# Gated cross-attention, then six layers of windowed attention and gated feed-forward

A Trainium2 kernel in raw Bass, and a series of changes to it. Each change is traced through the code, then its result is given.

A first loop over 16 batches runs a gated cross-attention and stores its result in `x1_dram`. Six layers follow, with `X0` and `X1` holding the two 128-channel halves of the activations: an attention phase interleaves the steps of one batch with the projections of the next in the order of `BATCH_STEPS`, and a feed-forward phase works on four tiles of 512 tokens. Weights arrive in 15 pieces a layer through two slots of `raw`; ACT writes a rounded high part, DVE the remainder, and `three` multiplies the parts in three passes. Every engine runs its own program, ordered by semaphores whose counts only grow, and `barrier` closes each phase for the tensor, ACT, DVE and pool engines. A last loop combines the result with `x1_dram` under a gate and stores `out`.

## The inputs

The reference program's inputs, by name, type and shape:

~~~text
x: float32 [16, 128, 256]
ctx_1024: float32 [16, 128, 256]
mask_BxSxS2_bf0: bool [16, 128, 128]
g_xattn: float32 [1]
g_ffn: float32 [1]
L0_xattn_Wq: float32 [256, 256]
L0_xattn_bq: float32 [256]
L0_xattn_Wk: float32 [256, 256]
L0_xattn_bk: float32 [256]
L0_xattn_Wv: float32 [256, 256]
L0_xattn_bv: float32 [256]
L0_xattn_Wo: float32 [256, 256]
L0_xattn_bo: float32 [256]
L0_ffn_Wqkv: float32 [6, 256, 3072]
L0_ffn_q_scale: float32 [6, 64]
L0_ffn_k_scale: float32 [6, 64]
L0_ffn_Wo: float32 [6, 1024, 256]
L0_ffn_ln_g: float32 [6, 256]
L0_ffn_ln_b: float32 [6, 256]
L0_ffn_W1: float32 [6, 256, 1364]
L0_ffn_b1: float32 [6, 1364]
L0_ffn_W2: float32 [6, 682, 256]
L0_ffn_b2: float32 [6, 256]
~~~

## The kernel

This version passes the check below. Parts that the changes do not touch are left out, as marked.

~~~python
from contextlib import ExitStack
import numpy as np
import concourse.bass as bass
from concourse import mybir
P = 128
ALU = mybir.AluOpType
ACT = mybir.ActivationFunctionType
F32 = mybir.dt.float32
F32R = mybir.dt.float32r
BF16 = mybir.dt.bfloat16
U8 = mybir.dt.uint8
AX_X = mybir.AxisListType.X
BATCH, SEQ, DIM = 16, 128, 256
KC = DIM // P
XH, XD = 16, 16
XPAD = 32
DEPTH, HEADS, DH = 6, 16, 64
WINDOW = 64
INNER = HEADS * DH
OC = INNER // P
FF = DIM * 4 * 2 // 3
FULL = FF // P
REST = FF - FULL * P
GATE0 = 64
HALF = DH // 2
CH = 512
HPC = CH // DH
GROUP = 4
TOK = 4 * SEQ
VA = DH + 1
XVA = XD + 1
NEG_MASK = -1e30
NEG_INF = -1e18
XW_LOADS = 16
XLINKS = 15
VECTORS = 9
BATCH_STEPS = [("S", 0), ("S", 1), ("A", 0), ("T", 0), ("A", 1), ("V", 0), ("B", 0), ("T", 1), ("S", 2),
               ("B", 1), ("V", 1), ("S", 3), ("A", 2), ("O", 0), ("T", 2), ("A", 3), ("V", 2), ("T", 3),
               ("B", 2), ("A", 4), ("V", 3), ("A", 5), ("B", 3), ("O", 1)]
FIRST_STEPS = [("A", 0), ("A", 1), ("B", 0), ("A", 2), ("B", 1), ("A", 3), ("A", 4), ("B", 2), ("A", 5), ("B", 3)]
QK_CHUNKS = [0, 1, 3, 4]
V_CHUNKS = [2, 5]
FFN_STEPS = [("U", 0), ("U", 1), ("D", 0), ("U", 2), ("M", 0), ("D", 1), ("U", 3), ("R", 0), ("D", 2),
             ("U", 4), ("N", 0), ("D", 3), ("U", 5), ("D", 4), ("D", 5), ("N", 1)]
def build(nc, x, ctx_1024, mask, g_xattn, g_ffn, Wq, bq, Wk, bk, Wv, bv, Wo, bo,
          Wqkv, q_scale, k_scale, Wout, ln_g, ln_b, W1, b1, W2, b2, rope, band, eye, out):
    with ExitStack() as stack:
        def sb(name, shape, dt=F32):
            return stack.enter_context(nc.sbuf_tensor(name, shape, dt))
        def sem(name):
            return stack.enter_context(nc.semaphore(name))
        bank = [stack.enter_context(nc.psum_tensor(f"bank{i}", [P, CH], F32)) for i in range(8)]
        X0 = sb("X0", [P, BATCH, SEQ])
        X1 = sb("X1", [P, BATCH, SEQ + 1])
        wqkv = sb("wqkv", [P, 2, KC, 3 * INNER], F32R)
        wout = sb("wout", [P, 2, OC, DIM], F32R)
        w1 = sb("w1", [P, 2, KC, 2 * FULL + 1, P], F32R)
        w2 = sb("w2", [P, 2, FULL + 1, DIM], F32R)
        parts = sb("parts", [P, 2 * OC * 2 * SEQ], F32R)
        xs = sb("xs", [P, 2, KC, SEQ], F32R)
        oT = parts[:, :].rearrange("p (s c t) -> p s c t", s=2, c=OC)
        xn_parts = parts[:, 0:2 * KC * TOK].rearrange("p (s c t) -> p s c t", s=2, c=KC)
        h_parts = parts[:, 2 * KC * TOK:].rearrange("p (b s t) -> p b s t", b=2, s=2)
        ident = sb("ident", [P, P])
        ident_bf = sb("ident_bf", [P, P], BF16)
        band_f = sb("band_f", [P, P])
        band_bf = sb("band_bf", [P, P], BF16)
        rope_t = sb("rope_t", [P, 4, DH])
        qk_scale = sb("qk_scale", [P, 2, DH])
        rope_q = sb("rope_q", [P, 2, 2, DH])
        inv_dim = sb("inv_dim", [P, P])
        ones = sb("ones", [P, XH])
        ln_gb = sb("ln_gb", [P, 2, KC])
        b1_t = sb("b1_t", [P, 2 * FULL + 1])
        b2_t = sb("b2_t", [P, KC])
        gates = sb("gates", [P, 4])
        half = sb("half", [P, 16])
        work = sb("work", [P, 12032])
        offset = [0]
        def part(n):
            a = offset[0]
            offset[0] += n
            assert offset[0] <= work.shape[1], offset[0]
            return work[:, a:a + n]
        raw = part(2 * 1024).rearrange("p (b n) -> p b n", b=2)
        after_raw = offset[0]
        m1 = part(2 * CH).rearrange("p (b n) -> p b n", b=2)
        m2 = part(2 * CH).rearrange("p (b n) -> p b n", b=2)
# ... lines 89 to 132 left out
        x1_dram = nc.dram_tensor("x_after_xattn", (BATCH, SEQ, DIM), F32, kind="Internal").ap()
# ... lines 134 to 137 left out
        x1_out = sem("x1_stored")
        phase_done = sem("phase_done")
        consts_act, half_ok, v_ones = sem("constants_made"), sem("exponents_ready"), sem("ones_beside_values")
        chain, xvar_ready, xrstd, xn_made = sem("xattn_chain"), sem("xattn_variance"), sem("xattn_rstd"), sem("xattn_normalised")
# ... lines 142 to 173 left out
        def barrier(eng, phase):
            eng.drain().then_inc(phase_done, 1)
            eng.wait_ge(phase_done, phase * 4 + 4)
        def attn_pieces(layer):
            r = Wqkv[layer].rearrange("(c p) n -> c p n", p=P)
            o = Wout[layer].rearrange("(c p) n -> p c n", p=P)
            for c in range(KC):
                for n in range(0, 3 * INNER, 1024):
                    yield P, r[c, :, n:n + 1024], [(0, 1024, lambda s, c=c, n=n: wqkv[:, s, c, n:n + 1024])]
            for c in range(0, OC, 4):
                yield P, o[:, c:c + 4, :], [(0, 1024, lambda s, c=c: wout[:, s, c:c + 4, :].rearrange("p c n -> p (c n)"))]
        def ffn_pieces(layer):
            r = W1[layer].rearrange("(c p) n -> c p n", p=P)
            d = W2[layer]
            for c in range(KC):
                for a in range(2):
                    g0 = GATE0 if a else 0
                    yield P, r[c, :, a * FF:(a + 1) * FF], [
                        (0, FULL * P, lambda s, c=c, a=a: w1[:, s, c, a * FULL:(a + 1) * FULL, :].rearrange("p m n -> p (m n)")),
                        (FULL * P, FF, lambda s, c=c, g0=g0: w1[:, s, c, 2 * FULL, g0:g0 + REST])]
            full = d[0:FULL * P, :].rearrange("(c p) n -> p c n", p=P)
            for c, n in ((0, 4), (4, 1)):
                yield P, full[:, c:c + n, :], [(0, n * DIM, lambda s, c=c, n=n: w2[:, s, c:c + n, :].rearrange("p c n -> p (c n)"))]
            yield REST, d[FULL * P:FF, :], [(0, DIM, lambda s: w2[0:REST, s, FULL, :])]
        ATTN_N, FFN_N = KC * 3 + OC // 4, KC * 2 + 3
        PIECES = ATTN_N + FFN_N
        def load_pieces(sp, pieces, base):
            for i, (rows, src, _) in enumerate(pieces):
                sp.wait_ge(raw_lo, base + i - 1 if i else base)
                n = 1
                for w in src.shape[1:]:
                    n *= w
                dst = raw[0:rows, i % 2, 0:n]
                if len(src.shape) == 3:
                    dst = dst.rearrange("p (c n) -> p c n", c=src.shape[1])
                sp.dma_start(dst, src).then_inc(raw_in[i % 2], 16)
        def raw_count(layer, kind, i):
            per = [(ATTN_N + 1) // 2 + (FFN_N + 1) // 2, ATTN_N // 2 + FFN_N // 2][i % 2]
            before = 0 if kind == 0 else [(ATTN_N + 1) // 2, ATTN_N // 2][i % 2]
            return (layer * per + (before + i // 2 + 1)) * 16
        def high_parts(act, pieces, layer, kind):
            for i, (rows, _, dests) in enumerate(pieces):
                act.wait_ge(raw_in[i % 2], raw_count(layer, kind, i))
                for k, (a, b, dst) in enumerate(dests):
                    ins = nc.scalar.copy(dst(0), raw[0:rows, i % 2, a:b])
                ins.then_inc(raw_hi, 1)
        def low_parts(dve, pieces, layer, kind):
            base = layer * PIECES + (ATTN_N if kind else 0)
            for i, (rows, _, dests) in enumerate(pieces):
                dve.wait_ge(raw_hi, base + i + 1)
                dve.wait_ge(raw_in[i % 2], raw_count(layer, kind, i))
                for k, (a, b, dst) in enumerate(dests):
                    ins = nc.vector.tensor_tensor(dst(1), raw[0:rows, i % 2, a:b], dst(0).bitcast(F32), ALU.subtract)
                ins.then_inc(raw_lo, 1)
        def three(pe, out_ap, lhs, rhs, first, last):
            pe.matmul(out_ap, lhs(0), rhs(0), start=first, stop=False)
            pe.matmul(out_ap, lhs(0), rhs(1), start=False, stop=False)
            return pe.matmul(out_ap, lhs(1), rhs(0), start=False, stop=last)
        def heads_of(u):
            return [HPC * (u // 2) + 2 * i + u % 2 for i in range(GROUP)]
        block = stack.enter_context(nc.Block())
        @block.sync
        def _(sp):
            for dst, src in ((ident, eye), (band_f, band)):
                sp.dma_start(dst[:, :], src).then_inc(loaded, 16)
            sp.dma_start(rope_t[:, :, :], rope).then_inc(loaded, 16)
            sp.dma_start(gates[:, 0:1], g_xattn.rearrange("(o n) -> o n", o=1).to_broadcast([P, 1])).then_inc(loaded, 16)
            sp.dma_start(gates[:, 1:2], g_ffn.rearrange("(o n) -> o n", o=1).to_broadcast([P, 1])).then_inc(loaded, 16)
            sp.wait_ge(consts, 1)
            for dst, src, c in ((xwq, Wq, 0), (xwk, Wk, 0), (xwq, Wq, 1), (xwk, Wk, 1)):
                sp.dma_start(dst[:, c, :, 0:XD], src[c * P:(c + 1) * P, :].rearrange("p (h d) -> p h d", h=XH)).then_inc(xw_loaded, 16)
            sp.dma_start(xwv, Wv.rearrange("(c p) n -> p c n", p=P)).then_inc(xw_loaded, 16)
            sp.dma_start(xwo, Wo.rearrange("(c p) n -> p c n", p=P)).then_inc(xw_loaded, 16)
            for a, b in ((0, bq), (1, bk)):
                for j in range(4):
                    sp.dma_start(bqk[32 * j:32 * j + XD, a, :], b.rearrange("(c j d) -> j d c", j=4, d=XD)[j],
                                 allow_slow_non_contiguous=True).then_inc(xw_loaded, 16)
            for a, b in ((0, bv), (1, bo)):
                sp.dma_start(bvo[:, a, :], b.rearrange("(o n) -> o n", o=1).to_broadcast([P, DIM])).then_inc(xw_loaded, 16)
            with sp.Fori(0, BATCH) as b:
                sp.wait_ge(x1_made, b)
                sp.wait_ge(mask_made, b)
                sp.wait_ge(ctx_mm, b)
                sp.dma_start(xin, x[b]).then_inc(x_in, 16)
                sp.dma_start(cin, ctx_1024[b]).then_inc(x_in, 16)
                sp.dma_start(mask8[:, :], mask[b]).then_inc(x_in, 16)
                sp.wait_ge(x1_made, b + 1)
                sp.dma_start(x1_dram[b], x1).then_inc(x1_out, 16)
            sp.wait_ge(x1_out, BATCH * 16)
            load_pieces(sp, list(attn_pieces(0)), 0)
            with sp.Fori(0, DEPTH) as layer:
                after = sp.snap((layer + 1) % DEPTH)
                ffn_base = sp.snap(layer * PIECES + ATTN_N)
                attn_base = sp.snap(layer * PIECES + PIECES)
                sp.wait_ge(phase_done, layer * 8 + 4)
                sp.dma_start(qk_scale[:, 0, :], q_scale[bass.ds(layer, 1), :].to_broadcast([P, DH])).then_inc(vec_in, 16)
                sp.dma_start(qk_scale[:, 1, :], k_scale[bass.ds(layer, 1), :].to_broadcast([P, DH])).then_inc(vec_in, 16)
                for a, b in ((0, ln_g), (1, ln_b)):
                    sp.dma_start(ln_gb[:, a, :], b[layer].rearrange("(c p) -> p c", p=P), allow_slow_non_contiguous=True).then_inc(vec_in, 16)
                sp.dma_start(b2_t[:, :], b2[layer].rearrange("(c p) -> p c", p=P), allow_slow_non_contiguous=True).then_inc(vec_in, 16)
                for a in range(2):
                    v = b1[layer][a * FF:(a + 1) * FF]
                    sp.dma_start(b1_t[:, a * FULL:(a + 1) * FULL], v[0:FULL * P].rearrange("(c p) -> p c", p=P),
                                 allow_slow_non_contiguous=True).then_inc(vec_in, 16)
                    sp.dma_start(b1_t[a * GATE0:a * GATE0 + REST, 2 * FULL:2 * FULL + 1],
                                 v[FULL * P:FF].rearrange("(p o) -> p o", o=1), allow_slow_non_contiguous=True).then_inc(vec_in, 16)
                load_pieces(sp, list(ffn_pieces(layer)), ffn_base)
                load_pieces(sp, list(attn_pieces(after)), attn_base)
            sp.wait_ge(phase_done, DEPTH * 8 + 4)
            with sp.Fori(0, BATCH) as b:
                sp.wait_ge(fin_ok, b)
                sp.dma_start(xin, x1_dram[b]).then_inc(fin_in, 16)
                sp.wait_ge(fin_ok, b + 1)
                sp.dma_start(out[b], x1).then_inc(fin_out, 16)
            sp.wait_ge(fin_out, BATCH * 16)
        @block.tensor
        def _(pe):
            pe.wait_ge(consts, 1)
            pe.wait_ge(consts_act, 1)
            pe.wait_ge(xw_loaded, XW_LOADS * 16)
            pe.wait_ge(loaded, 80)
            with pe.Fori(0, BATCH) as b:
                pe.wait_ge(x_in, b * 48 + 48)
                pe.wait_ge(xo_norm, b * 4)
                for c in range(KC):
                    ins = pe.transpose(bank[0][:, c * P:(c + 1) * P], cin[:, c * P:(c + 1) * P], ident[:, :])
                ins.then_inc(ctx_mm, 1)
                pe.wait_ge(xn_made, b * 2 + 1)
                pe.wait_ge(xoT_copied, b)
                for c in range(KC):
                    ins = pe.transpose(bank[1][:, c * P:(c + 1) * P], xnorm[:, c * P:(c + 1) * P], ident[:, :])
                ins.then_inc(xnT_mm, 1)
                pe.wait_ge(xT_copied, b * 2 + 1)
                pe.wait_ge(x1_made, b)
                for j in range(4):
                    for c in range(KC):
                        ins = pe.matmul(bank[2][:, j * P:(j + 1) * P], xwk[:, c, 4 * j:4 * j + 4, :],
                                        tT[:, 1, c, :], start=(c == 0), stop=(c == KC - 1))
                ins.then_inc(xk_mm, 1)
                pe.wait_ge(x_stored, b)
                for c in range(KC):
                    ins = pe.matmul(bank[3][:, 0:DIM], tT[:, 1, c, :], xwv[:, c, :], start=(c == 0), stop=(c == KC - 1))
                ins.then_inc(xv_mm, 1)
                pe.wait_ge(xT_copied, b * 2 + 2)
                for j in range(4):
                    for c in range(KC):
                        ins = pe.matmul(bank[4][:, j * P:(j + 1) * P], xwq[:, c, 4 * j:4 * j + 4, :],
                                        tT[:, 0, c, :], start=(c == 0), stop=(c == KC - 1))
                ins.then_inc(xq_mm, 1)
                def scores(j):
                    pe.wait_ge(xs_sub, b * 4 + max(0, j - 1))
                    pe.matmul(bank[5 + j % 2][:, :], ident_bf[:, :], maskf[:, None, :].to_broadcast([P, GROUP, SEQ]),
                              start=True, stop=True)
                    for i in range(GROUP):
                        r = slice(XPAD * j, XPAD * j + XD)
                        ins = pe.matmul(bank[5 + j % 2][:, i * P:(i + 1) * P], xqk[r, 0, i, :], xqk[r, 1, i, :],
                                        start=False, stop=True, skip_group_check=True)
                    ins.then_inc(xs_mm, 1)
                pe.wait_ge(mask_made, b + 1)
# ... lines 333 to 362 left out
            def a_step(c, gb):
                if c == 0:
                    pe.wait_ge(xs_ready, gb + 1)
                if c == 0:
                    pe.wait_ge(rotated, gb * 4)
                elif c == 1:
                    pe.wait_ge(v_copied, gb * 2)
                elif c in (2, 3, 5):
                    done = {2: 1, 3: 2, 5: 3}[c]
                    pe.wait_ge(rotated, gb * 4 + done)
                else:
                    pe.wait_ge(v_copied, gb * 2 + 1)
                col = (c % 3) * INNER + (c // 3) * CH
                for k in range(KC):
                    ins = three(pe, bank[c % 2][:, :], lambda s: xs[:, s, k, :],
                                lambda s: wqkv[:, s, k, col:col + CH], k == 0, k == KC - 1)
                ins.then_inc(qkv_mm, 1)
            def b_step(n, gb):
                pe.wait_ge(qk_ready, gb * 4 + n + 1)
                pe.wait_ge(b_copied, gb * 4 + n)
                for j in range(4):
                    ins = pe.transpose(bank[4][:, j * P:(j + 1) * P], qkr[:, n % 2, j * P:(j + 1) * P], ident[:, :])
                ins.then_inc(b_mm, 1)
# ... lines 386 to 408 left out
            def v_step(u, gb):
                pe.wait_ge(t_copied, gb * 4 + u + 1)
                pe.wait_ge(v_copied, gb * 2 + 1 + u // 2)
                pe.wait_ge(o_norm, gb * 4 + u)
                for i, h in enumerate(heads_of(u)):
                    ins = pe.matmul(bank[6][:, i * VA:(i + 1) * VA], probsT[:, u % 2, i * P:(i + 1) * P], vals[:, h, :],
                                    start=True, stop=True)
                ins.then_inc(v_mm, 1)
            def o_step(j, gb):
                pe.wait_ge(o_norm, gb * 4 + 2 * j + 2)
                pe.wait_ge(t_copied, gb * 4 + 2 * j + 2)
                for i in range(4):
                    h = HPC * j + 2 * i
                    ins = pe.transpose(bank[5][:, i * P:(i + 1) * P], outs[:, h:h + 2, :], ident[:, :])
                ins.then_inc(o_mm, 1)
            def w_step(gp):
                pe.wait_ge(o_lo, gp * 4 + 4)
                pe.wait_ge(x_added, gp)
                for m in range(KC):
                    for c in range(OC):
                        ins = three(pe, bank[7][:, m * 2 * SEQ:(m + 1) * 2 * SEQ], lambda s: wout[:, s, c, m * P:(m + 1) * P],
                                    lambda s: oT[:, s, c, :], c == 0, c == OC - 1)
                ins.then_inc(w_mm, 1)
            def attend(gb, nxt):
                for kind, n in BATCH_STEPS:
                    if kind in "AB":
                        if nxt is not None:
                            (a_step if kind == "A" else b_step)(n, nxt)
                    else:
                        {"S": s_step, "T": t_step, "V": v_step, "O": o_step}[kind](n, gb)
            def m_step(k, gt, t):
                pe.wait_ge(xn_ok, gt)
                pe.matmul(bank[6][:, :], inv_dim[:, :], X0[:, bass.ds(t * 4, 4), :], start=True, stop=False)
                pe.matmul(bank[6][:, :], inv_dim[:, :], X1[:, bass.ds(t * 4, 4), 0:SEQ], start=False, stop=True).then_inc(mean_mm, 1)
# ... lines 443 to 459 left out
            def u_step(m, gt):
                if m == 0:
                    pe.wait_ge(xn_lo, gt + 1)
                pe.wait_ge(h_ok, gt * 6 + max(0, m - 1))
                for a in range(2 if m < FULL else 1):
                    rows = P if m < FULL else GATE0 + REST
                    for c in range(KC):
                        ins = three(pe, bank[2 * (m % 2) + a][0:rows, :], lambda s: w1[:, s, c, a * FULL + m if m < FULL else 2 * FULL, 0:rows],
                                    lambda s: xn_parts[:, s, c, :], c == 0, c == KC - 1)
                ins.then_inc(u_mm, 1)
            def d_step(m, gt):
                pe.wait_ge(h_lo, gt * 6 + m + 1)
                if m == 0:
                    pe.wait_ge(f_added, gt)
                rows = P if m < FULL else REST
                for o in range(KC):
                    ins = three(pe, bank[4 + o][:, :], lambda s: w2[0:rows, s, m, o * P:(o + 1) * P],
                                lambda s: h_parts[0:rows, m % 2, s, :], m == 0, m == FULL)
                ins.then_inc(d_mm, 1)
            def feed(gt, nxt, t):
                for kind, n in FFN_STEPS:
                    if kind in "UD":
                        {"U": u_step, "D": d_step}[kind](n, gt)
                    elif nxt is not None:
                        {"M": m_step, "R": r_step, "N": n_step}[kind](n, nxt, t + 1)
            with pe.Fori(0, DEPTH) as layer:
                pe.wait_ge(raw_lo, layer * PIECES + ATTN_N)
                for kind, n in FIRST_STEPS:
                    (a_step if kind == "A" else b_step)(n, layer * BATCH)
                with pe.Fori(0, BATCH // 2 - 1) as pair:
                    gb = layer * BATCH + pair * 2
                    attend(gb, gb + 1)
# ... lines 492 to 497 left out
                barrier(pe, layer * 2 + 1)
                pe.wait_ge(raw_lo, layer * PIECES + PIECES)
                for kind, n in FFN_STEPS:
                    if kind in "MRN":
                        {"M": m_step, "R": r_step, "N": n_step}[kind](n, layer * 4, 0)
                with pe.Fori(0, 3) as t:
                    feed(layer * 4 + t, layer * 4 + t + 1, t)
                feed(layer * 4 + 3, None, 3)
                barrier(pe, layer * 2 + 2)
            with pe.Fori(0, BATCH) as b:
                pe.wait_ge(fin_copied, b + 1)
                for c in range(KC):
# ... lines 510 to 512 left out
        def _(act):
# ... lines 514 to 518 left out
            act.wait_ge(consts, 1)
            with act.Fori(0, BATCH) as b:
                act.wait_ge(ctx_mm, b + 1)
                act.wait_ge(xq_mm, b)
# ... lines 523 to 542 left out
            def a_step(c, gb):
                act.wait_ge(qkv_mm, gb * 6 + c + 1)
                src = bank[c % 2]
                if c in V_CHUNKS:
                    j = V_CHUNKS.index(c)
                    dst = vals[:, HPC * j:HPC * (j + 1), 0:DH]
                    nc.scalar.copy(dst, src[:, :].rearrange("p (h d) -> p h d", h=HPC)).then_inc(v_copied, 1)
                else:
                    n = QK_CHUNKS.index(c)
                    act.wait_ge(norms, gb * 4 + n)
                    nc.scalar.square(sq[:, :], src[:, :]).then_inc(squared, 1)
            def b_step(n, gb):
                act.wait_ge(b_mm, gb * 4 + n + 1)
                nc.scalar.copy(qkT[:, n, :], bank[4][:, :]).then_inc(b_copied, 1)
            def s_step(u, gb):
                act.wait_ge(s_sub, gb * 4 + u + 1)
                nc.scalar.activation(probs[:, u % 2, :], probs[:, u % 2, :], ACT.Exp, scale=8.0).then_inc(s_exp, 1)
            def t_step(u, gb):
                act.wait_ge(t_mm, gb * 4 + u + 1)
                act.wait_ge(v_mm, gb * 4 + max(0, u - 1))
                nc.scalar.copy(probsT[:, u % 2, :], bank[5][:, :]).then_inc(t_copied, 1)
            def o_step(j, gb, half_):
                act.wait_ge(o_mm, gb * 2 + j + 1)
                dst = oT[:, 0, 4 * j:4 * j + 4, half_ * SEQ:(half_ + 1) * SEQ]
                nc.scalar.copy(dst, bank[5][:, :].rearrange("p (c t) -> p c t", c=4)).then_inc(o_hi, 1)
# ... lines 568 to 594 left out
            def u_step(m, gt):
                act.wait_ge(u_mm, gt * 6 + m + 1)
                act.wait_ge(h_ok, gt * 6 + max(0, m - 1))
                if m < FULL:
                    ins = nc.scalar.activation(gelu[:, m % 2, :], bank[2 * (m % 2) + 1][:, :], ACT.Gelu,
                                               bias=b1_t[:, FULL + m:FULL + m + 1])
                else:
                    r = slice(GATE0, GATE0 + REST)
                    ins = nc.scalar.activation(gelu[0:REST, m % 2, :], bank[2 * (m % 2)][r, :], ACT.Gelu,
                                               bias=b1_t[r, 2 * FULL:2 * FULL + 1])
                ins.then_inc(gelu_ok, 1)
            def h_high(m, gt):
                rows = P if m < FULL else REST
                act.wait_ge(h_ok, gt * 6 + m + 1)
                act.wait_ge(d_mm, gt * 6 + max(0, m - 1))
                nc.scalar.copy(h_parts[0:rows, m % 2, 0, :], hf[0:rows, m % 2, :]).then_inc(h_hi, 1)
            def feed(gt, nxt):
                for kind, n in FFN_STEPS:
                    if kind == "U":
                        u_step(n, gt)
                        h_high(n, gt)
                    elif kind != "D" and nxt is not None:
                        ln_steps(kind, n, nxt)
            high_parts(act, list(attn_pieces(0)), 0, 0)
            with act.Fori(0, DEPTH) as layer:
                for kind, n in FIRST_STEPS:
                    (a_step if kind == "A" else b_step)(n, layer * BATCH)
                high_parts(act, list(ffn_pieces(0)), layer, 1)
                with act.Fori(0, BATCH // 2 - 1) as pair:
                    gb = layer * BATCH + pair * 2
                    gp = layer * (BATCH // 2) + pair
                    attend(gb, gb + 1, 0, gp)
                    attend(gb + 1, gb + 2, 1, gp)
                gb = layer * BATCH + BATCH - 2
                gp = layer * (BATCH // 2) + BATCH // 2 - 1
                attend(gb, gb + 1, 0, gp)
                attend(gb + 1, None, 1, gp)
                barrier(act, layer * 2 + 1)
                act.wait_ge(vec_in, (layer + 1) * VECTORS * 16)
                for kind, n in FFN_STEPS:
                    if kind in "MRN":
                        ln_steps(kind, n, layer * 4)
                high_parts(act, list(attn_pieces(0)), layer + 1, 0)
                with act.Fori(0, 3) as t:
                    feed(layer * 4 + t, layer * 4 + t + 1)
                feed(layer * 4 + 3, None)
                barrier(act, layer * 2 + 2)
        @block.vector
        def _(dve):
            nc.vector.memset(work[:, :], 0.0).then_inc(cleared, 1)
            dve.wait_ge(cleared, 1)
            nc.vector.memset(inv_dim[:, :], 1.0 / DIM)
            nc.vector.memset(X1[:, :, 0:1], 0.0)
            nc.vector.memset(b1_t[:, :], 0.0)
            nc.vector.memset(w1[:, :, :, 2 * FULL, REST:GATE0].bitcast(F32), 0.0)
            nc.vector.memset(xv[:, :, XD:XVA], 1.0).then_inc(consts, 1)
            dve.wait_ge(consts_act, 1)
            dve.wait_ge(xw_loaded, XW_LOADS * 16)
            dve.wait_ge(consts, 1)
            with dve.Fori(0, BATCH) as b:
                count = [0]
                def link(ins):
                    count[0] += 1
                    ins.then_inc(chain, 1)
                    dve.wait_ge(chain, b * XLINKS + count[0])
                def layernorm(src, k):
                    link(nc.vector.tensor_reduce(mv[:, 0:1], src, AX_X, ALU.add))
                    link(nc.vector.tensor_scalar(mv[:, 0:1], mv[:, 0:1], 1.0 / DIM, None, ALU.mult))
                    link(nc.vector.tensor_scalar(xcent, src, mv[:, 0:1], None, ALU.subtract))
                    nc.vector.tensor_tensor_reduce(out=xnorm, in0=xcent, in1=xcent, scale=1.0 / DIM, scalar=1e-5,
                                                   op0=ALU.mult, op1=ALU.add, accum_out=mv[:, 1:2]).then_inc(xvar_ready, 1)
                    dve.wait_ge(xrstd, b * 2 + k + 1)
                    nc.vector.tensor_scalar(xnorm, xcent, xr[:, 0:1], None, ALU.mult).then_inc(xn_made, 1)
                dve.wait_ge(x_in, b * 48 + 48)
                dve.wait_ge(x_mm, b)
                layernorm(xin, 0)
                dve.wait_ge(xs_mm, b * 4)
                nc.vector.tensor_scalar(maskf[:, :], mask8[:, :], NEG_INF, None, ALU.mult).then_inc(mask_made, 1)
                dve.wait_ge(xv_mm, b + 1)
                dve.wait_ge(xpv_mm, b * 4)
                nc.vector.tensor_tensor(xv[:, :, 0:XD], bank[3][:, 0:DIM].rearrange("p (h d) -> p h d", h=XH),
                                        bvo[:, 0, :].rearrange("p (h d) -> p h d", h=XH), ALU.add).then_inc(xv_ready, 1)
                def subtract_max(j):
                    dve.wait_ge(xs_mm, b * 4 + j + 1)
                    s3 = bank[5 + j % 2][:, :].rearrange("p (h t) -> p h t", h=GROUP)
                    link(nc.vector.tensor_reduce(xmax[:, j], s3, AX_X, ALU.max))
                    dve.wait_ge(xt_mm, b * 4 + max(0, j - 1))
                    nc.vector.tensor_tensor(xp[:, j % 2, :].rearrange("p (h t) -> p h t", h=GROUP), s3,
                                            xmax[:, j, :, None].to_broadcast([P, GROUP, SEQ]), ALU.subtract).then_inc(xs_sub, 1)
                subtract_max(0)
                for j in range(4):
                    if j < 3:
                        subtract_max(j + 1)
                    dve.wait_ge(xpv_mm, b * 4 + j + 1)
                    o3 = bank[0][:, 0:GROUP * XVA].rearrange("p (h d) -> p h d", h=GROUP)
                    link(nc.vector.reciprocal(xsum[:, j], o3[:, :, XD]))
                    nc.vector.tensor_tensor(xo.rearrange("p (i j) d -> p i j d", j=4)[:, :, j, :], o3[:, :, 0:XD],
                                            xsum[:, j, :, None].to_broadcast([P, GROUP, XD]), ALU.mult).then_inc(xo_norm, 1)
                dve.wait_ge(xwo_mm, b + 1)
                dve.wait_ge(x1_out, b * 16)
                link(nc.vector.tensor_tensor(x1, bank[2][:, 0:DIM], bvo[:, 1, :], ALU.add))
                nc.vector.scalar_tensor_tensor(out=x1, in0=x1, scalar=gates[:, 2:3], in1=xin, op0=ALU.mult,
                                               op1=ALU.add).then_inc(x1_made, 1)
                dve.wait_ge(x1_made, b + 1)
                dve.wait_ge(xnT_mm, b + 1)
# ... lines 700 to 714 left out
            def a_step(c, gb):
                if c in V_CHUNKS:
                    return
                n = QK_CHUNKS.index(c)
                a = n % 2
                dve.wait_ge(qkv_mm, gb * 6 + c + 1)
                dve.wait_ge(squared, gb * 4 + n + 1)
                dve.wait_ge(rope_sum, gb * 4 + max(0, n - 1))
                src = bank[c % 2][:, :].rearrange("p (h d) -> p h d", h=HPC)
                d1 = m1[:, n % 2, :].rearrange("p (h d) -> p h d", h=HPC)
                d2 = m2[:, n % 2, :].rearrange("p (h d) -> p h d", h=HPC)
                cos, sin = rope_q[:, a, 0, :], rope_q[:, a, 1, :]
                nc.vector.tensor_tensor(d2[:, :, 0:HALF], src[:, :, HALF:DH], sin[:, None, 0:HALF].to_broadcast([P, HPC, HALF]), ALU.mult)
                nc.vector.tensor_tensor(d2[:, :, HALF:DH], src[:, :, 0:HALF], sin[:, None, HALF:DH].to_broadcast([P, HPC, HALF]), ALU.mult)
                nc.vector.tensor_tensor(d1, src, cos[:, None, :].to_broadcast([P, HPC, DH]), ALU.mult).then_inc(rotated, 1)
                dve.wait_ge(rnorms, gb * 4 + n)
                nc.vector.tensor_reduce(norm2[:, n, :], sq[:, :].rearrange("p (h d) -> p h d", h=HPC), AX_X, ALU.add).then_inc(norm_sum, 1)
                dve.wait_ge(norm_sum, gb * 4 + n + 1)
                nc.vector.tensor_scalar(norm2[:, n, :], norm2[:, n, :], 1e-24, None, ALU.max).then_inc(norms, 1)
# ... lines 734 to 749 left out
            def o_step(j, gb, half_):
                dve.wait_ge(o_hi, gb * 2 + j + 1)
                cols = slice(half_ * SEQ, (half_ + 1) * SEQ)
                nc.vector.tensor_tensor(oT[:, 1, 4 * j:4 * j + 4, cols], bank[5][:, :].rearrange("p (c t) -> p c t", c=4),
                                        oT[:, 0, 4 * j:4 * j + 4, cols].bitcast(F32), ALU.subtract).then_inc(o_lo, 1)
# ... lines 755 to 765 left out
            def add_attention(gp, b):
                dve.wait_ge(w_mm, gp + 1)
                a0, a1 = X0[:, bass.ds(b, 2), :], X1[:, bass.ds(b, 2), 1:SEQ + 1]
                y = bank[7][:, :].rearrange("p (m b t) -> p m b t", m=KC, b=2)
                nc.vector.tensor_tensor(a0, a0, y[:, 0], ALU.add)
                nc.vector.tensor_tensor(a1, a1, y[:, 1], ALU.add).then_inc(x_added, 1)
# ... lines 772 to 793 left out
            def u_step(m, gt):
                rows = P if m < FULL else REST
                col = m if m < FULL else 2 * FULL
                dve.wait_ge(gelu_ok, gt * 6 + m + 1)
                dve.wait_ge(h_lo, gt * 6 + max(0, m - 1))
# ... lines 799 to 804 left out
            def add_ffn(gt, t):
                dve.wait_ge(d_mm, gt * 6 + 6)
                a0, a1 = X0[:, bass.ds(t * 4, 4), :], X1[:, bass.ds(t * 4, 4), 1:SEQ + 1]
                for o, a in enumerate((a0, a1)):
                    ins = nc.vector.scalar_tensor_tensor(out=a, in0=bank[4 + o][:, :].rearrange("p (b t) -> p b t", b=4),
                                                         scalar=b2_t[:, o:o + 1], in1=a, op0=ALU.add, op1=ALU.add)
                ins.then_inc(f_added, 1)
            def feed(gt, nxt, t):
                for kind, n in FFN_STEPS:
                    if kind == "U":
                        u_step(n, gt)
                    elif kind == "D":
                        if n == FULL:
                            add_ffn(gt, t)
                    elif nxt is not None:
                        ln_steps(kind, n, nxt, t + 1)
            low_parts(dve, list(attn_pieces(0)), 0, 0)
            with dve.Fori(0, DEPTH) as layer:
                dve.wait_ge(vec_in, (layer + 1) * VECTORS * 16)
                for a in range(2):
# ... lines 825 to 831 left out
                for kind, n in FIRST_STEPS:
                    if kind == "A":
                        a_step(n, layer * BATCH)
                low_parts(dve, list(ffn_pieces(0)), layer, 1)
                with dve.Fori(0, BATCH // 2 - 1) as pair:
                    gb = layer * BATCH + pair * 2
                    attend(gb, gb + 1, 0, pair * 2)
# ... lines 839 to 842 left out
                attend(gb + 1, None, 1, BATCH - 1)
                add_attention(layer * (BATCH // 2) + BATCH // 2 - 1, BATCH - 2)
                barrier(dve, layer * 2 + 1)
                for kind, n in FFN_STEPS:
                    if kind in "MRN":
                        ln_steps(kind, n, layer * 4, 0)
                low_parts(dve, list(attn_pieces(0)), layer + 1, 0)
                with dve.Fori(0, 3) as t:
                    feed(layer * 4 + t, layer * 4 + t + 1, t)
                feed(layer * 4 + 3, None, 3)
                barrier(dve, layer * 2 + 2)
                nc.vector.memset(vals[:, :, DH:VA], 1.0).then_inc(v_ones, 1)
            with dve.Fori(0, BATCH) as b:
                dve.wait_ge(fin_mm, b)
                nc.vector.tensor_copy(xoT[:, 0, :], X0[:, bass.ds(b, 1), :])
                nc.vector.tensor_copy(xoT[:, 1, :], X1[:, bass.ds(b, 1), 1:SEQ + 1]).then_inc(fin_copied, 1)
                dve.wait_ge(fin_mm, b + 1)
                dve.wait_ge(fin_in, b * 16 + 16)
                dve.wait_ge(fin_out, b * 16)
                nc.vector.scalar_tensor_tensor(out=x1, in0=bank[0][:, 0:DIM], scalar=gates[:, 3:4], in1=xin, op0=ALU.mult,
                                               op1=ALU.add).then_inc(fin_ok, 1)
        @block.gpsimd
        def _(pool):
            nc.gpsimd.memset(half[:, :], -0.5).then_inc(half_ok, 1)
            pool.wait_ge(half_ok, 1)
            with pool.Fori(0, BATCH) as b:
                for k in range(2):
                    pool.wait_ge(xvar_ready, b * 2 + k + 1)
                    pool.wait_ge(xn_made, b * 2 + k)
                    nc.gpsimd.tensor_tensor(xr[:, 0:1], mv[:, 1:2], half[:, 0:1], ALU.pow).then_inc(xrstd, 1)
            barrier(pool, 0)
            def a_step(c, gb):
                if c in V_CHUNKS:
                    return
                n = QK_CHUNKS.index(c)
                pool.wait_ge(rotated, gb * 4 + n + 1)
                pool.wait_ge(b_mm, gb * 4 + max(0, n - 1))
                nc.gpsimd.tensor_tensor(qkr[:, n % 2, :], m1[:, n % 2, :], m2[:, n % 2, :], ALU.add).then_inc(rope_sum, 1)
                pool.wait_ge(norms, gb * 4 + n + 1)
                pool.wait_ge(qk_ready, gb * 4 + n)
                nc.gpsimd.tensor_tensor(rnorm[:, n, :], norm2[:, n, :], half[:, 0:HPC], ALU.pow).then_inc(rnorms, 1)
                pool.wait_ge(rnorms, gb * 4 + n + 1)
                pool.wait_ge(rope_sum, gb * 4 + n + 1)
                q3 = qkr[:, n % 2, :].rearrange("p (h d) -> p h d", h=HPC)
                nc.gpsimd.tensor_tensor(q3, q3, rnorm[:, n, :, None].to_broadcast([P, HPC, DH]), ALU.mult).then_inc(qk_ready, 1)
            with pool.Fori(0, DEPTH) as layer:
                with pool.Fori(0, BATCH) as b:
                    for c in range(6):
                        a_step(c, layer * BATCH + b)
                barrier(pool, layer * 2 + 1)
                for t in range(4):
                    gt = layer * 4 + t
                    pool.wait_ge(var_ok, gt + 1)
                    pool.wait_ge(bc_mm, gt)
                    nc.gpsimd.tensor_tensor(rstd4, var4, half[:, 0:4], ALU.pow).then_inc(rstd_ok, 1)
                barrier(pool, layer * 2 + 2)
_INS = ['x', 'ctx_1024', 'mask_BxSxS2_bf0', 'g_xattn', 'g_ffn', 'L0_xattn_Wq', 'L0_xattn_bq', 'L0_xattn_Wk',
        'L0_xattn_bk', 'L0_xattn_Wv', 'L0_xattn_bv', 'L0_xattn_Wo', 'L0_xattn_bo', 'L0_ffn_Wqkv', 'L0_ffn_q_scale',
        'L0_ffn_k_scale', 'L0_ffn_Wo', 'L0_ffn_ln_g', 'L0_ffn_ln_b', 'L0_ffn_W1', 'L0_ffn_b1', 'L0_ffn_W2', 'L0_ffn_b2']
def shape_constants():
    f = np.float32
    half = np.arange(0, DH, 2, dtype=f)
    freqs = np.arange(SEQ, dtype=f)[:, None] * (f(1.0) / f(10000.0) ** (half / f(DH)))[None, :]
    power = (np.arange(SEQ, dtype=f) - f(SEQ // 2)) / f(WINDOW // 2)
    scale = ((half + f(0.4 * DH)) / f(1.4 * DH))[None, :] ** power[:, None]
    cos, sin = np.cos(freqs), np.sin(freqs)
    signed = lambda a: np.concatenate([-a, a], -1)
    twice = lambda a: np.concatenate([a, a], -1)
    rope = np.stack([twice(cos * scale), signed(sin * scale), twice(cos / scale), signed(sin / scale)], 1).astype(f)
    i, j = np.arange(SEQ)[:, None], np.arange(SEQ)[None, :]
    band = np.where((i < j) | (i > j + WINDOW), f(NEG_MASK), f(0)).astype(f)
    return {"rope": rope, "band": band, "eye": np.eye(P, dtype=f)}
def kernel(**inputs):
    import concourse.bacc as _bacc
    from concourse.bass_utils import run_bass_kernel_spmd as _run
    nc = _bacc.Bacc("TRN2", target_bir_lowering=False, num_devices=1)
    arrays, args = {}, []
    given = [(n, inputs[n]) for n in _INS] + list(shape_constants().items())
    for name, a in given:
        a = np.ascontiguousarray(a)
        arrays[f"in_{name}_dram"] = a
        args.append(nc.dram_tensor(f"in_{name}_dram", a.shape, mybir.dt.from_np(a.dtype), kind="ExternalInput").ap())
    args.append(nc.dram_tensor("out_0_dram", (BATCH, SEQ, DIM), F32, kind="ExternalOutput").ap())
    build(nc, *args)
    r = _run(nc, [arrays], core_ids=[0])
    return r.results[0]["out_0_dram"]
~~~

## The check

Each version is built for the chip and then run in the instruction-level simulator with its race detector on. The run must end, and the outputs must be finite and agree with the reference within bounds. A version can fail by a data race (a PSUM bank conflict among them), a semaphore race, a deadlock, NaN or inf, wrong values, a read of memory that it has not written, or a refusal by the build. The simulator fills memory that was never written with NaN and refuses most reads of bytes that still belong to an earlier tile.

## Change 1, to the kernel above

~~~diff
--- before.py
+++ after.py
@@ -277,8 +277,9 @@
                                  allow_slow_non_contiguous=True).then_inc(vec_in, 16)
                     sp.dma_start(b1_t[a * GATE0:a * GATE0 + REST, 2 * FULL:2 * FULL + 1],
                                  v[FULL * P:FF].rearrange("(p o) -> p o", o=1), allow_slow_non_contiguous=True).then_inc(vec_in, 16)
-                load_pieces(sp, list(ffn_pieces(layer)), ffn_base)
-                load_pieces(sp, list(attn_pieces(after)), attn_base)
+                load_pieces(sp, list(ffn_pieces(layer)), layer * PIECES + ATTN_N)
+                sp.wait_ge(phase_done, layer * 8 + 8)
+                load_pieces(sp, list(attn_pieces(after)), layer * PIECES + PIECES)
             sp.wait_ge(phase_done, DEPTH * 8 + 4)
             with sp.Fori(0, BATCH) as b:
                 sp.wait_ge(fin_ok, b)
~~~

The change passes the piece bases to `load_pieces` as direct expressions and makes the sync engine wait on `phase_done` before it loads the next attention weights. Two things are to be checked: whether `phase_done` can reach `layer * 8 + 8` without any piece loaded after that wait, and whether the `raw_lo` thresholds built from the inline bases equal those built from `ffn_base` and `attn_base`.

Each `barrier` takes one increment of `phase_done` from each of four engines, so phase p ends at `p * 4 + 4`, and `layer * 8 + 8` is phase `layer * 2 + 1`, the barrier after attention. Ahead of it the tensor engine waits for `raw_lo` at `layer * PIECES + ATTN_N`, and ACT and DVE convert `ffn_pieces(0)`, which brings `raw_lo` to `layer * PIECES + PIECES`. The sync engine issues this layer's nine `vec_in` loads and seven feed-forward pieces before the new wait; this layer's attention pieces came before the loop or in its previous pass. The next attention pieces are converted under `layer + 1`, after that barrier on both ACT and DVE. All four engines arrive without them, so the wait is met.

`ffn_base` and `attn_base` were snapped from the same two expressions that are now passed. With `ATTN_N` 8 and `PIECES` 15 the bases are 8 and 15 at layer 0, 83 and 90 at layer 5. `load_pieces` still waits for `base` at pieces 0 and 1 and for `base + i - 1` afterwards, so slot `i % 2` is refilled only after the low part of the piece two before.

Verdict: it passes the check.

Result: the version passed the check.

## Change 2, on top of change 1

~~~diff
--- before.py
+++ after.py
@@ -263,8 +263,6 @@
             load_pieces(sp, list(attn_pieces(0)), 0)
             with sp.Fori(0, DEPTH) as layer:
                 after = sp.snap((layer + 1) % DEPTH)
-                ffn_base = sp.snap(layer * PIECES + ATTN_N)
-                attn_base = sp.snap(layer * PIECES + PIECES)
                 sp.wait_ge(phase_done, layer * 8 + 4)
                 sp.dma_start(qk_scale[:, 0, :], q_scale[bass.ds(layer, 1), :].to_broadcast([P, DH])).then_inc(vec_in, 16)
                 sp.dma_start(qk_scale[:, 1, :], k_scale[bass.ds(layer, 1), :].to_broadcast([P, DH])).then_inc(vec_in, 16)
@@ -647,7 +645,6 @@
             nc.vector.memset(inv_dim[:, :], 1.0 / DIM)
             nc.vector.memset(X1[:, :, 0:1], 0.0)
             nc.vector.memset(b1_t[:, :], 0.0)
-            nc.vector.memset(w1[:, :, :, 2 * FULL, REST:GATE0].bitcast(F32), 0.0)
             nc.vector.memset(xv[:, :, XD:XVA], 1.0).then_inc(consts, 1)
             dve.wait_ge(consts_act, 1)
             dve.wait_ge(xw_loaded, XW_LOADS * 16)
@@ -891,7 +888,7 @@
                     for c in range(6):
                         a_step(c, layer * BATCH + b)
                 barrier(pool, layer * 2 + 1)
-                for t in range(4):
+                with pool.Fori(0, 4) as t:
                     gt = layer * 4 + t
                     pool.wait_ge(var_ok, gt + 1)
                     pool.wait_ge(bc_mm, gt)
@@ -921,6 +918,8 @@
     given = [(n, inputs[n]) for n in _INS] + list(shape_constants().items())
     for name, a in given:
         a = np.ascontiguousarray(a)
+        if a.dtype == np.bool_:
+            a = a.view(np.uint8)
         arrays[f"in_{name}_dram"] = a
         args.append(nc.dram_tensor(f"in_{name}_dram", a.shape, mybir.dt.from_np(a.dtype), kind="ExternalInput").ap())
     args.append(nc.dram_tensor("out_0_dram", (BATCH, SEQ, DIM), F32, kind="ExternalOutput").ap())
~~~

The change removes two snapped bases and the memset of `w1` columns `REST:GATE0`, makes the pool's `t` loop a `Fori`, and views boolean inputs as uint8. Two things are to be checked: whether every `w1` element that `u_step` reads at `m == FULL` is written beforehand, and whether the `var_ok` and `bc_mm` thresholds take the same values on each pass of the `Fori`.

`FF` is 682, so `FULL` is 5 and `REST` is 42. Into block `2 * FULL` of `w1` the pieces store `g0:g0 + REST` with `g0` 0 or `GATE0`: columns 0 to 41 and 64 to 105, high part by ACT, low part by DVE. At `m == FULL` the tensor engine's `u_step` takes `rows` as `GATE0 + REST`, 106, and reads `0:rows` of that block. Columns 42 to 63 were filled by the deleted memset, and `w1` is a tensor of its own that the memset of `work` does not touch. The first `("U", 5)` of layer 0 therefore reads 22 columns that hold nothing.

By the Trainium skill's page "TensorE: Matmul & The Clock Gate" a matmul forms `lhsT.T @ rhs`, so on a chip these columns would fill only output partitions 42 to 63, between the value rows and the gate rows; the simulator refuses the read itself.

In the pool loop `gt = layer * 4 + t` still runs 4L to 4L + 3 in layer L, so the thresholds on `var_ok` and `bc_mm` are unchanged and play no part.

Verdict: it reads memory that it has not written, or goes out of bounds.

Result: the version read memory that it had not written, or went out of bounds.

~~~text
RuntimeError: Attempt to read data for sbuf tensor w1 (id: 10) accessed memory that's partially uninitialized
~~~

## Change 3, on top of change 1

~~~diff
--- before.py
+++ after.py
@@ -263,8 +263,6 @@
             load_pieces(sp, list(attn_pieces(0)), 0)
             with sp.Fori(0, DEPTH) as layer:
                 after = sp.snap((layer + 1) % DEPTH)
-                ffn_base = sp.snap(layer * PIECES + ATTN_N)
-                attn_base = sp.snap(layer * PIECES + PIECES)
                 sp.wait_ge(phase_done, layer * 8 + 4)
                 sp.dma_start(qk_scale[:, 0, :], q_scale[bass.ds(layer, 1), :].to_broadcast([P, DH])).then_inc(vec_in, 16)
                 sp.dma_start(qk_scale[:, 1, :], k_scale[bass.ds(layer, 1), :].to_broadcast([P, DH])).then_inc(vec_in, 16)
@@ -891,7 +889,7 @@
                     for c in range(6):
                         a_step(c, layer * BATCH + b)
                 barrier(pool, layer * 2 + 1)
-                for t in range(4):
+                with pool.Fori(0, 4) as t:
                     gt = layer * 4 + t
                     pool.wait_ge(var_ok, gt + 1)
                     pool.wait_ge(bc_mm, gt)
~~~

The change removes the snapped `ffn_base` and `attn_base` and turns the pool engine's unrolled loop over `t` into a `Fori`. Two things are to be checked: whether the waits on `var_ok` and `bc_mm` take the right value of `gt` on every pass of the runtime loop, and whether nothing left in the sync program depends on the two removed values.

`gt = layer * 4 + t` gave 4L to 4L + 3 in layer L while `t` was a Python integer. Under `with pool.Fori(0, 4) as t:` the register counts 0 to 3 in the same order, so `pool.wait_ge(var_ok, gt + 1)` asks for 1 to 24 over six layers and `pool.wait_ge(bc_mm, gt)` for 0 to 23. The pool program already forms `layer * BATCH + b` from two nested loop registers. `rstd4`, `var4` and `half[:, 0:4]` carry no index by `t`, so one body serves every pass and raises `rstd_ok` four times a layer. `barrier(pool, layer * 2 + 2)` stands outside the loop and runs once.

The sync program passes `layer * PIECES + ATTN_N` and `layer * PIECES + PIECES` to `load_pieces` directly. The removed names were local to that function, which is printed in full, and no remaining line in it uses them. The bases are 15L + 8 and 15L + 15; `low_parts` adds one to `raw_lo` per piece, 8 and then 7 a layer, so each base is the count once every earlier piece is converted.

Verdict: it passes the check.

Result: the version passed the check.

## Change 4, to the kernel above

~~~diff
--- before.py
+++ after.py
@@ -890,7 +890,7 @@
                     for c in range(6):
                         a_step(c, layer * BATCH + b)
                 barrier(pool, layer * 2 + 1)
-                for t in range(4):
+                with pool.Fori(0, 4) as t:
                     gt = layer * 4 + t
                     pool.wait_ge(var_ok, gt + 1)
                     pool.wait_ge(bc_mm, gt)
@@ -920,6 +920,8 @@
     given = [(n, inputs[n]) for n in _INS] + list(shape_constants().items())
     for name, a in given:
         a = np.ascontiguousarray(a)
+        if a.dtype == np.bool_:
+            a = a.view(np.uint8)
         arrays[f"in_{name}_dram"] = a
         args.append(nc.dram_tensor(f"in_{name}_dram", a.shape, mybir.dt.from_np(a.dtype), kind="ExternalInput").ap())
     args.append(nc.dram_tensor("out_0_dram", (BATCH, SEQ, DIM), F32, kind="ExternalOutput").ap())
~~~

The change turns the pool engine's unrolled loop over `t` into a `Fori` and views boolean input arrays as uint8 before they are declared. Two things are to be checked: whether `var_ok` and `bc_mm` are awaited at the right counts when `gt` comes from two loop registers, and whether the mask viewed as uint8 still matches what the load into `mask8` expects.

`for t in range(4):` unrolled four bodies with `gt` 4L to 4L + 3 in layer L. As a runtime loop, `t` takes 0, 1, 2, 3 and `layer * 4 + t` is formed from two registers, just as the tensor program forms it under `with pe.Fori(0, 3) as t:`. The waits therefore ask for `var_ok` at 4L + 1 to 4L + 4 and for `bc_mm` at 4L to 4L + 3, the unrolled values. The operands `rstd4`, `var4` and `half[:, 0:4]` do not depend on `t`. `rstd_ok` rises 24 times over six layers, and the barrier that follows stays outside the inner loop.

A boolean array has one byte per element, so `a.view(np.uint8)` preserves its shape and its 0 and 1 bytes. The DRAM tensor is declared from the viewed `a.dtype`, and the same array is handed over in `arrays`. The sync engine copies `mask[b]` into `mask8`, a byte tile by its name; since the Trainium skill's page "DMA: Bandwidth & Descriptors" reserves casts for GpSimd, a plain uint8 copy is what fits. `mask8` times `NEG_INF` then gives 0 or -1e18.

Verdict: it passes the check.

Result: the version passed the check.
